# A change to a kernel

A Trainium2 kernel in Tile. Each change is traced through the code before it is run; then its result is given, and at the end why.

## The kernel

This version passes the check below. Parts that the changes do not touch are left out, as marked.

~~~python
import math
import numpy as _np
from contextlib import ExitStack
import concourse.bass as bass
import concourse.tile as tile
from concourse import mybir
from concourse.bass import ts
from concourse.masks import make_identity
from concourse._compat import with_exitstack
F32 = mybir.dt.float32
I32 = mybir.dt.int32
BF16 = mybir.dt.bfloat16
# ... lines 13 to 16 left out
P = 128
B = 16
S = 128
D = 256
KC = D // P
G = 4
GB = B // G
TG = GB * S
# ... lines 25 to 27 left out
E0 = 8
# ... lines 29 to 33 left out
VW = 32
# ... lines 35 to 37 left out
SC1 = 512 // P
NC1 = RC1 + SC1
NGRP = 4
EPG = E1 // NGRP
TOP1 = 4
NEG = -1.0e30
# ... lines 44 to 54 stand in the diff
    nc = tc.nc
    sync = nc.sync
    cst = ctx.enter_context(tc.tile_pool(name="cst", bufs=1))
    res = ctx.enter_context(tc.tile_pool(name="res", bufs=1))
    ident = cst.tile([P, P], F32, name="ident")
    make_identity(nc, ident)
    mhalf = cst.tile([P, B], F32, name="mhalf")
    nc.gpsimd.memset(mhalf, -0.5)
    caus = cst.tile([P, P], F32, name="caus")
    nc.gpsimd.memset(caus, 0.0)
    nc.gpsimd.affine_select(
        out=caus, in_=caus, compare_op=ALU.is_ge, fill=NEG, base=0,
        pattern=[[1, P]], channel_multiplier=-1,
    )
    def head_mask(name, nh, dh, val):
        t = cst.tile([P, nh], F32, name=name)
        nc.gpsimd.memset(t, val)
        nc.gpsimd.affine_select(
            out=t, in_=t, compare_op=ALU.is_ge, fill=0.0, base=0,
            pattern=[[-dh, nh]], channel_multiplier=1,
        )
        nc.gpsimd.affine_select(
            out=t, in_=t, compare_op=ALU.is_ge, fill=0.0, base=dh - 1,
            pattern=[[dh, nh]], channel_multiplier=-1,
# ... lines 79 to 83 left out
    def rev_iota(name, n):
        t = cst.tile([P, n], F32, name=name)
        nc.gpsimd.iota(
            t, pattern=[[-1, n]], base=n, channel_multiplier=0,
            allow_small_or_imprecise_dtypes=True,
        )
        return t
    rev8 = rev_iota("rev8", E0)
    before = cst.tile([P, P], BF16, name="before")
    nc.gpsimd.memset(before, 1.0)
    nc.gpsimd.affine_select(
        out=before, in_=before, compare_op=ALU.is_ge, fill=0.0, base=-1,
        pattern=[[1, P]], channel_multiplier=-1,
    )
    onesb = cst.tile([P, P], BF16, name="onesb")
    nc.gpsimd.memset(onesb, 1.0)
    pcol = cst.tile([P, 1], F32, name="pcol")
    nc.gpsimd.iota(pcol, pattern=[[0, 1]], base=0, channel_multiplier=1, allow_small_or_imprecise_dtypes=True)
# ... lines 102 to 113 stand in the diff
        iota16, pattern=[[1, E1]], base=0, channel_multiplier=0, allow_small_or_imprecise_dtypes=True
    )
    lower = cst.tile([P, NGRP, NGRP], F32, name="lower")
    nc.gpsimd.memset(lower, 1.0)
    nc.gpsimd.affine_select(
        out=lower, in_=lower, compare_op=ALU.is_ge, fill=0.0, base=-1,
        pattern=[[1, NGRP], [-1, NGRP]], channel_multiplier=0,
    )
    x_g = [res.tile([P, GB, D], F32, name=f"x{g}") for g in range(G)]
    def new_xnT(g):
        return res.tile([P, KC, TG], F32, tag="xnT", name="xnT", bufs=4)
    def tok(ap, g):
        return ap[g * GB : (g + 1) * GB].rearrange("b s d -> s b d")
    def bc(ap, shape):
        return ap.unsqueeze(len(shape) - 1).to_broadcast(shape)
    def pick_first_max(pool, l3, n, rev, rows, key):
        m = pool.tile([P, rows], F32, tag=key + "m", name=key + "m")
        nc.vector.tensor_reduce(m, l3, AX.X, ALU.max)
        sc = pool.tile([P, rows, n], F32, tag=key + "s", name=key + "s")
# ... lines 133 to 141 left out
    dr = ctx.enter_context(tc.tile_pool(name="dr", bufs=1, space=bass.MemoryType.DRAM))
    wp = ctx.enter_context(tc.tile_pool(name="w0", bufs=1))
    w0_stack = ExitStack()
    s2c = w0_stack.enter_context(tc.tile_pool(name="s2c", bufs=1))
    s2 = w0_stack.enter_context(tc.tile_pool(name="s2", bufs=2))
    s2p = w0_stack.enter_context(tc.tile_pool(name="s2p", bufs=1, space=PSUM))
    st1_stack = ExitStack()
    s1c = st1_stack.enter_context(tc.tile_pool(name="s1c", bufs=1))
    s1 = st1_stack.enter_context(tc.tile_pool(name="s1", bufs=2))
# ... lines 151 to 193 left out
    def load_shared(e):
# ... lines 195 to 201 left out
        shw.append((w13[:, 0], w13[:, 1], w2))
# ... lines 203 to 205 left out
    sync.dma_start(out=rw1, in_=a["L1_ffn_router_w_T"].rearrange("(c p) e -> p c e", p=P))
    rb1 = wp.tile([P, E1], F32, name="rb1")
    sync.dma_start(out=rb1, in_=a["L1_ffn_correction_bias"].partition_broadcast(P))
    m_d = [dr.tile([P, S], F32, name=f"m_d{g}") for g in range(G)]
# ... lines 210 to 220 stand in the diff
    tx0, tx1, tf0, tf1 = (gt[:, i : i + 1] for i in range(4))
    nc.vector.tensor_scalar(lsg, lsg, tx0, None, ALU.mult)
    tf1h = cst.tile([P, 1], F32, name="tf1h")
# ... lines 224 to 232 left out
    nc.vector.tensor_tensor(
        bkm, bc(bk, [P, KC, 2]), hpar.unsqueeze(1).to_broadcast([P, KC, 2]), ALU.mult
# ... lines 235 to 240 left out
    def ln_stats(key, pool):
        g = key[1]
        mv = pool.tile([P, GB, 2], F32, name="ln_mv")
        rs = pool.tile([P, GB], F32, name="ln_rs")
        ln_g[key] = (mv, rs)
        for t in range(GB):
            st = pool.tile([P, 6], F32, name="ln_st1")
            nc.vector.bn_stats(st, x_g[g][:, t, :])
# ... lines 249 to 259 stand in the diff
    def ln_turn(key, pr, psum):
        if pr == 0:
            xnT_g[key] = new_xnT(key[1])
        xn = ln_g.pop((key, pr))
        tp = psum.tile([P, KC, 2, P], F32, tag="tp", name="ln_tp", bufs=2)
        for i in range(2):
            for c in range(KC):
                nc.tensor.transpose(tp[:, c, i, :], xn[:, i, ts(c, P)], ident)
        nc.scalar.copy(xnT_g[key][:, :, ts(pr, 2 * P)], tp.rearrange("p c i s -> p c (i s)"))
    def apply1(g, pr):
        ln_apply((1, g), pr, s1.tile([P, 2, D], F32, tag="xn", name="xn"))
    def apply2(g, pr):
        t = g * GB + 2 * pr
        xn = s2.tile([P, 2, D], F32, tag="xn2", name="xn2", bufs=3)
        ln_apply((2, g), pr, xn)
        sync.dma_start(out=xn_d.rearrange("(t p) d -> p t d", p=P)[:, t : t + 2, :], in_=xn)
    def gate_proj(g):
        ps = s2p.tile([P, 2, P], F32, tag="tp", name="gps", bufs=2)
# ... lines 278 to 309 left out
        mt = s2p.tile([P, 2, P], F32, tag="tp", name="mt", bufs=2)
# ... lines 311 to 317 left out
    def k_proj(g, o):
# ... lines 319 to 323 left out
        kz = s1.tile([P, 2, TG], F32, tag="kst", name="kst")
# ... lines 325 to 361 left out
    def mlstm_scores(b, q):
# ... lines 363 to 367 left out
        for c in range(KC):
            for j in range(2):
                rows = ts(2 * q + j, DH0)
# ... lines 371 to 379 left out
        hp = s2p.tile([P, NH0 // 2, S], F32, tag="tp", name="hp", bufs=2)
# ... lines 381 to 392 left out
        pb = s2p.tile([P, NH0, 2 * DH0], F32, tag="tp", name="pb", bufs=2)
# ... lines 394 to 412 left out
    def mlstm_close(b):
# ... lines 414 to 416 left out
        xt = x_g[g][:, i, :]
# ... lines 418 to 439 left out
    def shared_down(g, e, t):
        yp = s2p.tile([P, D], F32, tag="e", name="yp", bufs=4)
        for f in range(HC0):
            nc.tensor.matmul(
                yp, sh_g[g, e * HC0 + f][:, ts(t, P)], shw[e][2][:, f, :], start=(f == 0), stop=(f == HC0 - 1)
            )
        xt = x_g[g][:, t, :]
        nc.vector.tensor_tensor(xt, yp, xt, ALU.add)
# ... lines 448 to 450 left out
    lg = s2c.tile([P, B, E0], F32, name="lg0")
    def logits0(g):
        ps = s2p.tile([P, GB, E0], F32, tag="tp", name="r0ps", bufs=2)
        for i in range(GB):
            for c in range(KC):
                nc.tensor.matmul(
                    ps[:, i, :], xnT_g[2, g][:, c, ts(i, P)], rw0[:, c, :], start=(c == 0), stop=(c == KC - 1)
                )
# ... lines 459 to 468 stand in the diff
        nc.vector.scalar_tensor_tensor(lg, oh1, NEG, lg, ALU.mult, ALU.add)
        m2, oh2 = pick_first_max(s2c, lg, E0, rev8, B, "pb")
        ohb = s2c.tile([P, B * E0], BF16, name="ohb")
        nc.vector.tensor_tensor(
            ohb.rearrange("p (t e) -> p t e", e=E0), oh1, oh2, ALU.add
        )
        yield
        pre = s2p.tile([P, B, E0], F32, tag="qp0", name="pre")
        nc.tensor.matmul(pre.rearrange("p t e -> p (t e)"), before, ohb, start=True, stop=True)
        tot = s2p.tile([P, B, E0], F32, tag="qp1", name="tot")
        nc.tensor.matmul(tot.rearrange("p t e -> p (t e)"), onesb, ohb, start=True, stop=True)
        yield
        tt = s2c.tile([P, E0, B], F32, name="tt")
        nc.vector.tensor_copy(tt, tot.rearrange("p t e -> p e t"))
        inc = s2c.tile([P, E0, B], F32, name="inc")
        nc.vector.tensor_tensor_scan(
            inc.rearrange("p e t -> p (e t)"), segm.rearrange("p e t -> p (e t)"),
# ... lines 486 to 492 left out
        end = s2c.tile([P, E0], F32, name="end")
        nc.vector.tensor_tensor_scan(end, onesf, ntf, 0.0, ALU.mult, ALU.add)
        nc.vector.tensor_tensor(ntf, end, ntf, ALU.subtract)
        yield
        nc.vector.tensor_tensor(inc, inc, tt, ALU.subtract)
        nc.vector.scalar_tensor_tensor(
            inc, bc(ntf, [P, E0, B]), float(P), inc, ALU.mult, ALU.add
        )
        slot = s2c.tile([P, B, E0], F32, name="slot")
        nc.vector.tensor_tensor(slot, pre, inc.rearrange("p e t -> p t e"), ALU.add)
        tp = s2p.tile([P, 2, NT0], F32, tag="e", name="tok", bufs=4)
        los = []
        def add_tokens(n, lo, hi):
            for t in range(B // 2):
                nc.tensor.matmul(
                    tp.rearrange("p k i -> p (k i)"), lo[:, t, :],
                    hi[:, n % 2 * B // 2 + t].rearrange("p k i -> p (k i)"),
                    start=(n == 0 and t == 0), stop=(n == 3 and t == B // 2 - 1),
                )
        for j, oh in enumerate((oh1, oh2)):
            pr = s2c.tile([P, B, E0], F32, tag=("pas", "pbs")[j], name=f"pr{j}")
# ... lines 514 to 522 stand in the diff
            yield
            hi = s2c.tile([P, B, 2, NT0], BF16, name=f"hi{j}")
            nc.vector.tensor_tensor(
                hi[:, :, 1, :], tidx[:, 0:NT0].unsqueeze(1).to_broadcast([P, B, NT0]), bc(qf, [P, B, NT0]), ALU.is_equal
# ... lines 527 to 533 stand in the diff
                lo = s2c.tile([P, B // 2, P], BF16, tag="lo", name="lo", bufs=2)
                nc.vector.tensor_tensor(
                    lo, tidx.unsqueeze(1).to_broadcast([P, B // 2, P]), bc(sf[:, ts(q, B // 2)], [P, B // 2, P]),
                    ALU.is_equal,
                )
                if los:
                    add_tokens(*los.pop())
                los.append((2 * j + q, lo, hi))
# ... lines 542 to 550 stand in the diff
            cm, bc(tidx[:, 0:NT0], [P, NT0, E0]), end.unsqueeze(1).to_broadcast([P, NT0, E0]), ALU.is_ge
        )
        ef = s2c.tile([P, NT0], F32, name="ef")
        nc.vector.tensor_reduce(ef, cm, AX.X, ALU.add)
        nc.vector.tensor_scalar(ef, ef, float(E0 - 1), float(WROW), ALU.min, ALU.mult)
        nc.vector.tensor_copy(ei, ef)
        yield
        e2, w1 = wt_j[1], wt_j[0]
        nc.vector.tensor_tensor(e2, m2, m1, ALU.subtract)
        nc.scalar.activation(e2, e2, AF.Exp)
        nc.vector.tensor_scalar(w1, e2, 1.0, None, ALU.add)
# ... lines 562 to 578 stand in the diff
            out=mb, in_=a["mask_BxSxS2_ff1"][g * GB : (g + 1) * GB].rearrange("b q k -> q b k")
        )
        nc.gpsimd.tensor_scalar(mb, mb, -1.0, 1.0, ALU.mult, ALU.add)
        nc.gpsimd.tensor_scalar(mb, mb, 10000.0, 0.0, ALU.mult, ALU.add)
        masks[g] = mb
    units = {}
    def at(step, place, *fs):
        units.setdefault((step, place), []).extend(fs)
    def run(step, place):
        for f, *args in units.pop((step, place), ()):
            f(*args)
    r0 = route0()
    def pump0(n):
        for _ in range(n):
            next(r0, None)
    NB = G * GB
    ENG = {nc.tensor.engine, nc.vector.engine, nc.scalar.engine, nc.gpsimd.engine}
    for g in range(G):
        s0 = GB * g
        k1, k2 = (1, g), (2, g)
        s0 = GB * g - (g > 0)
# ... lines 600 to 607 left out
        s0 = GB * g
# ... lines 609 to 639 left out
    with tc.manual_schedule(engines=ENG):
        for b in range(-4, last + 1):
# ... lines 642 to 649 left out
            if 0 <= b < NB:
                mlstm_scores(b, 1)
            if 0 <= b - 1 < NB:
                mlstm_values(b - 1)
            if 0 <= b + 1 < NB:
                mlstm_decay(b + 1, 0)
            if 0 <= b - 2 < NB:
                mlstm_close(b - 2)
            run(b, 1)
            if 0 <= b - 1 < NB:
                mlstm_back(b - 1)
            if 0 <= b + 1 < NB:
                mlstm_decay(b + 1, 1)
            run(b, 2)
            if 0 <= b + 2 < NB:
                mlstm_load(b + 2)
            if b == NB + 1:
                st1_stack.close()
                we = we_stack.enter_context(tc.tile_pool(name="we", bufs=1))
                w1e = we.tile([P, E0 * WROW], F32, name="w1e")
                w3e = we.tile([P, E0 * WROW], F32, name="w3e")
                w2e = we.tile([P, E0 * WROW], F32, name="w2e")
                for e in range(E0):
                    for w_, n in ((w1e, "w1"), (w3e, "w3"), (w2e, "w2")):
                        src = a[f"L0_ffn_{n}_T"][e].rearrange("(c p) f -> p c f", p=P)
                        sync.dma_start(
                            out=w_[:, ts(e, WROW)].rearrange("p (c f) -> p c f", f=src.shape[2]), in_=src
                        )
    assert not units
    def tile_load(i):
        xt = s2.tile([P, D], F32, tag="xt", name="xt", bufs=4)
        nc.gpsimd.indirect_dma_start(
            out=xt, out_offset=None,
            in_=xn_d[:, :], in_offset=bass.IndirectOffsetOnAxis(ap=ti[:, i : i + 1], axis=0),
            bounds_check=B * S - 1,
        )
# ... lines 686 to 693 stand in the diff
            nc.tensor.transpose(tp[:, c, :], xt[:, ts(c, P)], ident)
        xT = s2.tile([P, KC, P], F32, tag="xT", name="xT", bufs=3)
        nc.vector.tensor_copy(xT, tp)
        return xT
    def tile_up(i, xT):
        ev = nc.values_load(
            ei[0:1, i : i + 1], engines=[mybir.EngineType.PE], min_val=0, max_val=(E0 - 1) * WROW,
            skip_runtime_bounds_check_because="a count of at most E0 - 1, times WROW",
# ... lines 702 to 704 left out
        for w_, ps in ((w1e, gp), (w3e, up)):
            for c in range(KC):
                nc.tensor.matmul(
                    ps, xT[:, c, :], w_[:, bass.ds(ev + c * HID0, HID0)],
                    start=(c == 0), stop=(c == KC - 1),
                )
        sg = s2.tile([P, HID0], F32, tag="sg", name="tsg")
        nc.scalar.activation(sg, gp, AF.Silu)
        h = s2.tile([P, HID0], F32, tag="hT", name="h", bufs=6)
        nc.vector.tensor_tensor(h, up, sg, ALU.mult)
        return i, ev, h
    def tile_down(i, ev, h):
        tp = s2p.tile([P, HC0, P], F32, tag="tp", name="htp", bufs=2)
        for f in range(HC0):
            nc.tensor.transpose(tp[:, f, :], h[:, ts(f, P)], ident)
        hT = s2.tile([P, HC0, P], F32, tag="hT", name="thT", bufs=6)
        nc.scalar.copy(hT, tp)
        yp = s2p.tile([P, D], F32, tag=f"qp{i % 2}", name="typ")
        for f in range(HC0):
            nc.tensor.matmul(
                yp, hT[:, f, :], w2e[:, bass.ds(ev + f * D, D)], start=(f == 0), stop=(f == HC0 - 1)
# ... lines 726 to 736 stand in the diff
    sync.dma_start(out=va0, in_=va_d[0][:, 0:2])
    kz_g[0], va_g[0, 0] = kz0, va0
    mb0 = wp.tile([P, GB, S], F32, name="mb0")
# ... lines 740 to 747 stand in the diff
        cur = tile_up(i, xTs.pop(0))
        if i + 2 < NT0:
            xTs.append(tile_in(i + 2))
        if pend is not None:
            tile_down(*pend)
# ... lines 753 to 766 stand in the diff
            if f:
                add0(f - 1, yg[f - 1])
        add0(GB - 1, yg[GB - 1])
        ln_stats(("q", 0), s2)
        shared_down(g, 0, 0)
        shared_down(g, 0, 1)
        for pr in range(2):
            ln_apply(("q", 0), pr, s2.tile([P, 2, D], F32, tag="sg", name="xn_q"))
# ... lines 775 to 777 left out
    w4 = ctx.enter_context(tc.tile_pool(name="w4", bufs=1))
    w3_stack = ExitStack()
    s3 = w3_stack.enter_context(tc.tile_pool(name="s3", bufs=2))
    s3p = w3_stack.enter_context(tc.tile_pool(name="s3p", bufs=1, space=PSUM))
    def load_k(g):
        kz_g[g] = s3.tile([P, KC, 2, TG], F32, tag="kz", name="kz")
        sync.dma_start(out=kz_g[g], in_=kz_d[g])
    def load_va(g, pr):
        va_g[g, pr] = s3.tile([P, 2, NH1, VW], F32, tag="va", name="va", bufs=3)
        sync.dma_start(out=va_g[g, pr], in_=va_d[g][:, 2 * pr : 2 * pr + 2])
    def new_mask():
        return s3.tile([P, GB, S], F32, tag="mb", name="mb")
    load_va(0, 1)
    wsh = wp.tile([P, 2, KC, SC1 * P], F32, tag="w130", name="wsh")
    wsg, wsu = wsh[:, 0], wsh[:, 1]
    wsd = wp.tile([P, SC1, D], F32, tag="w20", name="wsd")
    wgu = w4.tile([P, KC * NGRP * 2 * GW], F32, name="wgu")
    wrd = w4.tile([P, RC1 * D], F32, name="wrd")
    def load_ws(t, n):
        sync.dma_start(out=t, in_=a[f"L1_ffn_shared_{n}_w_T"].rearrange("(c p) f -> p c f", p=P))
    def load_w(c):
        for j, n in enumerate(("gate", "up")):
            src = a[f"L1_ffn_{n}_w_T"].rearrange("(c p) (g f) -> p c g f", p=P, g=NGRP)
            dst = wgu.rearrange("p (c g j f) -> p c g j f", c=KC, g=NGRP, j=2)
            sync.dma_start(out=dst[:, c, :, j, :], in_=src[:, c])
    def load_wd():
        sync.dma_start(
# ... lines 805 to 812 stand in the diff
        return s3p.tile([P, TG], F32, tag="e", name=name, bufs=2)
    qT_g, route_g = {}, {}
    sc_b, mx_b, cp_b, pT_b = {}, {}, {}, {}
    def q_proj(g, o):
        if o == 0:
            qT_g[g] = s3.tile([P, KC, TG], F32, tag="qT", name="qT")
        ps = big("qps")
        for c in range(KC):
            nc.tensor.matmul(
                ps, wq[:, c, ts(o, P)], xnT_g["q", g][:, c, :], start=(c == 0), stop=(c == KC - 1)
# ... lines 823 to 826 left out
    def scores(b):
        g, i = divmod(b, GB)
        mx_b[b] = s3.tile([P, NH1], F32, tag="mx", name="mx", bufs=3)
        sp = [s3p.tile([P, KC, 2, S], F32, tag=f"sp{r}", name=f"sp{r}") for r in range(NR)]
        for c in range(KC):
            for r in range(NR):
                rows = ts(r, VW)
# ... lines 834 to 852 left out
    def turn(b, r):
        sc = sc_b.pop((b, r))
        tp = s3p.tile([P, HQ, S], F32, tag="tp", name="tp", bufs=2)
# ... lines 856 to 860 left out
    def values(b):
        g, i = divmod(b, GB)
        cp = s3p.tile([P, NR, S], F32, tag="tp", name="cp", bufs=2)
# ... lines 864 to 870 left out
        cT = s3.tile([P, NR, S], F32, tag="cT", name="cT")
        nc.scalar.copy(cT, cp)
        cp_b[b] = cT
    def close(b):
        g, i = divmod(b, GB)
        cT = cp_b.pop(b)
        pv = s3p.tile([P, NH1, VW], F32, tag="tp", name="pv", bufs=2)
# ... lines 878 to 886 left out
        xt = x_g[g][:, i, :]
        nc.gpsimd.tensor_tensor(xt, xt, o.rearrange("p h d -> p (h d)"), ALU.add)
    hs_g = {}
    def shared4_gate(g, f):
        gp = big("sgp")
        for c in range(KC):
            nc.tensor.matmul(
                gp, wsg[:, c, ts(f, P)], xnT_g["m", g][:, c, :], start=(c == 0), stop=(c == KC - 1)
            )
        th = s3.tile([P, TG], F32, tag="th", name="th")
        nc.scalar.activation(th, gp, AF.Tanh, scale=0.5)
        hs_g[g, f] = (th, gp)
    def shared4_up(g, f):
        up = big("sup")
        for c in range(KC):
            nc.tensor.matmul(
                up, wsu[:, c, ts(f, P)], xnT_g["m", g][:, c, :], start=(c == 0), stop=(c == KC - 1)
            )
        th, gp = hs_g[g, f]
        h = s3.tile([P, TG], F32, tag="hs4", name="hs4", bufs=5)
        nc.vector.scalar_tensor_tensor(h, th, 1.0, gp, ALU.add, ALU.mult)
        nc.vector.tensor_tensor(h, h, up, ALU.mult)
        hs_g[g, f] = h
    def shared4_down(g, t):
        yp = big("yps")[:, 0:D]
        for f in range(SC1):
            nc.tensor.matmul(
                yp, hs_g[g, f][:, ts(t, P)], wsd[:, f, :], start=(f == 0), stop=(f == SC1 - 1)
            )
        xt = x_g[g][:, t, :]
        nc.vector.scalar_tensor_tensor(xt, yp, tf1h, xt, ALU.mult, ALU.add)
    def route4(g):
        xnT = xnT_g["m", g]
        ps = big("r1ps")[:, 0 : GB * E1].rearrange("p (t e) -> p t e", t=GB)
        for i in range(GB):
            for c in range(KC):
# ... lines 923 to 931 stand in the diff
        nc.vector.tensor_scalar(scr, scr, 1.0, None, ALU.add)
        nc.vector.reciprocal(scr, scr)
        sb = s3.tile([P, GB, E1], F32, name="sb")
        nc.vector.tensor_tensor(sb, scr, rb1.unsqueeze(1).to_broadcast([P, GB, E1]), ALU.add)
        yield
# ... lines 937 to 948 left out
        yield
# ... lines 950 to 970 left out
        yield
# ... lines 972 to 975 left out
        nc.vector.tensor_tensor(
            oh, if8.unsqueeze(3).to_broadcast(shp),
            iota16.unsqueeze(1).unsqueeze(1).to_broadcast(shp), ALU.is_equal,
        )
        nc.vector.tensor_reduce(sb, oh.rearrange("p t k e -> p t e k"), AX.X, ALU.max)
        yield
        nc.vector.tensor_tensor(scr, scr, sb, ALU.mult)
        den = s3.tile([P, GB], F32, name="den")
        nc.vector.tensor_reduce(den, scr, AX.X, ALU.add)
        nc.vector.tensor_scalar(den, den, 1e-20, None, ALU.add)
# ... lines 986 to 994 stand in the diff
            pc, sel.unsqueeze(2).to_broadcast(shp), lower.unsqueeze(1).to_broadcast(shp), ALU.mult
        )
        pn = s3.tile([P, BH, NGRP], F32, name="pn", bufs=1)
        nc.vector.tensor_reduce(pn.rearrange("p t g -> p (t g)"), pc.rearrange("p t g h -> p (t g) h"), AX.X, ALU.add)
        selb = s3.tile([P, BH * NGRP], BF16, name="selb", bufs=1)
        nc.vector.tensor_copy(selb, sel.rearrange("p t g -> p (t g)"))
        yield
        n_ = BH * NGRP
        pt = big("pre1")
        pre = pt[:, 0:n_]
        nc.tensor.matmul(pre, before, selb, start=True, stop=True)
        tot = pt[:, n_ : 2 * n_]
        nc.tensor.matmul(tot, onesb, selb, start=True, stop=True)
        yield
        oh = [s3.tile([P, BH, NGRP], F32, name=f"oh1_{j}", bufs=1) for j in range(2)]
        nc.vector.scalar_tensor_tensor(oh[0], pn, 0.0, sel, ALU.is_equal, ALU.mult)
        nc.vector.tensor_tensor(oh[1], sel, oh[0], ALU.subtract)
        tt = s3.tile([P, NGRP, BH], F32, name="tt1", bufs=1)
# ... lines 1013 to 1019 stand in the diff
        nt = s3.tile([P, NGRP], I32, name="nt1", bufs=1)
        nc.vector.tensor_scalar(nt, inc[:, :, BH - 1], float(P - 1), None, ALU.add)
        nc.vector.tensor_scalar(nt, nt, 7, None, ALU.logical_shift_right)
        ntf = s3.tile([P, NGRP], F32, name="ntf1", bufs=1)
        nc.vector.tensor_copy(ntf, nt)
        end = s3.tile([P, NGRP], F32, name="end1", bufs=1)
        nc.vector.tensor_tensor_scan(end, onesf[:, 0:NGRP], ntf, 0.0, ALU.mult, ALU.add)
        nc.vector.tensor_tensor(ntf, end, ntf, ALU.subtract)
        yield
        nc.vector.tensor_tensor(inc, inc, tt, ALU.subtract)
        nc.vector.scalar_tensor_tensor(inc, bc(ntf, [P, NGRP, BH]), float(P), inc, ALU.mult, ALU.add)
        slot = s3.tile([P, BH, NGRP], F32, name="slot1", bufs=1)
# ... lines 1032 to 1085 stand in the diff
            wg, xt[:, D:XR].rearrange("p (g e) -> p e g", g=NGRP),
            og_h[hf][:, i, :].unsqueeze(1).to_broadcast([P, EPG, NGRP]), ALU.mult,
        )
        w = s3.tile([P, EPG], F32, tag="wt1", name="wt1", bufs=4)
        tp = s3p.tile([P, KC, P], F32, tag="tp", name="xtp1", bufs=2)
        for c in range(KC):
            nc.tensor.transpose(tp[:, c, :], xt[:, ts(c, P)], ident)
        xT = s3.tile([P, HQ, S], F32, tag="pT", name="xT1", bufs=4)[:, 0:KC, :]
        nc.vector.tensor_copy(xT, tp)
# ... lines 1095 to 1101 stand in the diff
            skip_runtime_bounds_check_because="a count of at most NGRP - 1, times the width of a group",
        )
        gu = s3p.tile([P, TG], F32, tag=f"sp{n % 2}", name="gu1")
        for c in range(KC):
            nc.tensor.matmul(
                gu, xT[:, c, :], wgu[:, bass.ds(ev + c * NGRP * 2 * GW, 2 * GW)],
                start=(c == 0), stop=(c == KC - 1),
            )
        th = s3.tile([P, HQ * S], F32, tag="sc", name="th1", bufs=7)[:, 0:GW]
        nc.scalar.activation(th, gu[:, 0:GW], AF.Silu)
        for e in range(EPG):
            nc.scalar.activation(th[:, ts(e, H1)], th[:, ts(e, H1)], AF.Copy, scale=w[:, e : e + 1])
        h = s3.tile([P, HQ * S], F32, tag="sc", name="h1", bufs=7)[:, 0:GW]
# ... lines 1115 to 1121 stand in the diff
        for f in range(2):
            nc.tensor.transpose(tp[:, f, :], h[:, ts(f, P)], ident)
        hT = s3.tile([P, HQ, S], F32, tag="sc", name="hT1", bufs=7)[:, 0:2, :]
# ... lines 1125 to 1131 stand in the diff
        for f in range(2):
# ... lines 1133 to 1176 stand in the diff
        for _ in range(n):
            next(route_g[g], None)
    def pump_sort(hf, n=1):
        if ("s", hf) not in route_g:
            route_g["s", hf] = sort4(hf)
        for _ in range(n):
            next(route_g["s", hf], None)
    for g in range(G):
# ... lines 1185 to 1191 stand in the diff
        else:
            n = 3 * (s0 - 3) + 2 * (g == 1)
            at(*divmod(n, 3), (ln_stats, q, s3))
            at(*divmod(n + 1, 3), (apply3, q, 0))
            at(*divmod(n + 2, 3), (ln_turn, q, 0, s3p), (apply3, q, 1))
            at(*divmod(n + 3, 3), (ln_turn, q, 1, s3p))
        at(s0 - 1, 0, (q_proj, g, 0))
        at(s0 - 1, 1, (q_proj, g, 1))
        if g == G - 1:
            break
        at(s0 + 5, 2, (ln_stats, m, s3))
        at(s0 + 6, 0, (apply3, m, 0))
        at(s0 + 6, 1, (ln_turn, m, 0, s3p), (apply3, m, 1))
        at(s0 + 6, 2, (ln_turn, m, 1, s3p))
        at(s0 + 7, 0, (shared4_gate, g, 0))
        at(s0 + 7, 1, (pump, g))
        at(s0 + 7, 2, (pump, g, 2))
        at(s0 + 8, 0, (pump, g, 2))
        at(s0 + 8, 1, (pump, g, 2))
        at(s0 + 8, 2, (pump, g))
        n = 3 * (s0 + 7) + 1
        for f in range(SC1):
            at(*divmod(n + 2 * f, 3), (shared4_up, g, f))
            if f + 1 < SC1:
                at(*divmod(n + 2 * f + 1, 3), (shared4_gate, g, f + 1))
        n += 2 * SC1
        for t in range(0, GB, 2):
            at(*divmod(n + t // 2 - 1, 3), (shared4_down, g, t), (shared4_down, g, t + 1))
    for b, f in enumerate(
# ... lines 1221 to 1244 stand in the diff
                if 0 < b < NB:
                    load_va(b // GB, 1)
            if b >= 0 and b // GB + 1 < G:
# ... lines 1248 to 1254 left out
            old = b - 1 if 0 < b <= NB else None
            sp = scores(b) if 0 <= b < NB else None
            if 0 <= b - 2 < NB:
                values(b - 2)
            for hf in range(2):
                if old is not None:
# ... lines 1261 to 1263 left out
                    if sp:
                        softmax(b, r, sp[r])
                run(b, hf)
# ... lines 1267 to 1293 stand in the diff
def _gate_cols(v):
    w = _t(v)
    return _np.concatenate([w, w, _np.zeros((w.shape[0], 16), w.dtype)], axis=1)
def _gate_rows(v):
    return _np.tile(_np.concatenate([v, v, _np.zeros(16, v.dtype)]), GB)
def _heads(v):
    w = v.reshape(v.shape[:-1] + (4, KC, 2, DH1))
    return w.swapaxes(-4, -3).reshape(v.shape)
_LAYOUT = {
    "x": ("x", None),
    "ctx_1024": ("ctx_1024", None),
    "ctx_T": ("ctx_1024", lambda v: v.reshape(B * S, D).T),
# ... lines 1306 to 1356 left out
~~~

## The check

Each version is built for the chip and then run in the instruction-level simulator with its race detector on. The run must end, and the outputs must be finite and agree with the reference within bounds. A version can fail by a data race, a semaphore race, a deadlock, NaN or inf, wrong values, a read of memory that it has not written, or a refusal by the build. The simulator fills memory that was never written with NaN and refuses most reads of bytes that still belong to an earlier tile. Tile gives a tile its slot at its first write; tiles of one tag take their slots in the order in which the code first writes them, while other ready work may be reordered; a deadlock over slots is found when the kernel is built. The race detector takes semaphore waits and drains, with what follows from them, as order. Queue order serves between TensorE's matmuls and transposes, except in the row-tile case below; on another engine it does not order a compute instruction's write after an earlier compute instruction's read, whatever the distance. It also counts as data races, when nothing orders them, two engines on one PSUM bank and 32-partition quadrant, reads included; two matmuls from different row tiles of one tiling mode into one bank and quadrant; and two Pool instructions in which different Q7 cores both read or both write the same 16 partitions, the cores being counted from each operand's start partition. A wait on an engine's compute instruction covers its earlier compute instructions. Most reads of SBUF or PSUM bytes last written under another tensor's name are refused, padding included.

## Change 1, to the kernel above

~~~diff
--- before.py
+++ after.py
@@ -44,11 +44,10 @@
 NT0 = (2 * B * S + E0 * (P - 1)) // P
 NS0 = NT0 * P
 WROW = KC * HID0
-NHF = 2
-BH = B // NHF
+PARTS = ((0, B - GB), (B - GB, GB))
 GW = EPG * H1
-NT1 = (2 * BH * S + NGRP * (P - 1)) // P
-NS1 = NT1 * P
+NT1 = [(2 * n * S + NGRP * (P - 1)) // P for _, n in PARTS]
+NY = 3 * B * S
 XR = D + E1
 @with_exitstack
 def flamingo_kernel(ctx: ExitStack, tc: tile.TileContext, a: dict, out: bass.AP):
@@ -102,12 +101,19 @@
     segm = cst.tile([P, E0, B], F32, name="segm")
     nc.gpsimd.memset(segm, 1.0)
     nc.gpsimd.memset(segm[:, :, 0:1], 0.0)
-    segm1 = cst.tile([P, NGRP, BH], F32, name="segm1")
-    nc.gpsimd.memset(segm1, 1.0)
-    nc.gpsimd.memset(segm1[:, :, 0:1], 0.0)
+    segm1 = []
+    for h, (_, n) in enumerate(PARTS):
+        t = cst.tile([P, NGRP, n], F32, name=f"segm1_{h}")
+        nc.gpsimd.memset(t, 1.0)
+        nc.gpsimd.memset(t[:, :, 0:1], 0.0)
+        segm1.append(t)
     tidx = cst.tile([P, P], F32, name="tidx")
     nc.gpsimd.iota(
         tidx, pattern=[[1, P]], base=0, channel_multiplier=0, allow_small_or_imprecise_dtypes=True
+    )
+    spare = cst.tile([P, NT0], F32, name="spare")
+    nc.gpsimd.iota(
+        spare, pattern=[[P, NT0]], base=NY, channel_multiplier=1, allow_small_or_imprecise_dtypes=True
     )
     iota16 = cst.tile([P, E1], F32, name="iota16")
     nc.gpsimd.iota(
@@ -210,11 +216,9 @@
     xn_d = dr.tile([B * S, D], F32, name="xn_d")
     kz_d = [dr.tile([P, KC, 2, TG], F32, name=f"kz_d{g}") for g in range(G)]
     va_d = [dr.tile([P, GB, NH1, VW], F32, name=f"va_d{g}") for g in range(G)]
-    ys_d = dr.tile([NS0, D], F32, name="ys_d")
-    xs1_d = [dr.tile([NS1, XR], F32, name=f"xs1_{h}") for h in range(NHF)]
-    ys1_d = [dr.tile([NS1, D], F32, name=f"ys1_{h}") for h in range(NHF)]
-    zero = cst.tile([P, XR], F32, name="zero")
-    nc.gpsimd.memset(zero, 0.0)
+    y0_d = dr.tile([NY + NS0, D], F32, name="y0_d")
+    xr_d = [dr.tile([n * S, XR], F32, name=f"xr_d{h}") for h, (_, n) in enumerate(PARTS)]
+    y1_d = [dr.tile([NY + n * P, D], F32, name=f"y1_d{h}") for h, n in enumerate(NT1)]
     onesf = cst.tile([P, E0], F32, name="onesf")
     nc.gpsimd.memset(onesf, 1.0)
     nc.scalar.activation(gt, gt, AF.Tanh)
@@ -249,11 +253,11 @@
             nc.vector.bn_aggr(mv[:, t, :], st)
         nc.gpsimd.tensor_scalar(rs, mv[:, :, 1], LN_EPS, None, ALU.add)
         nc.gpsimd.tensor_tensor(rs, rs, mhalf[:, 0:GB], ALU.pow)
-    def ln_apply(key, pr, xn):
+    def ln_apply(key, pr, xn, eng=nc.vector):
         mv, rs = ln_g[key]
         for i in range(2):
             t = 2 * pr + i
-            nc.vector.tensor_scalar(
+            eng.tensor_scalar(
                 xn[:, i, :], x_g[key[1]][:, t, :], mv[:, t, 0:1], rs[:, t : t + 1], ALU.subtract, ALU.mult
             )
         ln_g[key, pr] = xn
@@ -459,10 +463,19 @@
         nc.vector.tensor_tensor(
             lg[:, ts(g, GB), :], ps, rb0.unsqueeze(1).to_broadcast([P, GB, E0]), ALU.add
         )
-    si_j = [cst.tile([P, B], I32, name=f"si{j}") for j in range(2)]
     wt_j = [cst.tile([P, B], F32, name=f"wt{j}") for j in range(2)]
     ei = s2c.tile([P, NT0], I32, name="ei")
     ti = s2c.tile([P, NT0], I32, name="ti")
+    di = s2c.tile([P, NT0], I32, name="di")
+    def slot_tokens(pool, tp, n, ti, di, key):
+        tf = pool.tile([P, n], F32, name=key + "tf")
+        nc.vector.tensor_scalar(tf, tp[:, 1, :], float(P), None, ALU.mult)
+        nc.vector.tensor_tensor(tf, tf, tp[:, 0, :], ALU.add)
+        nc.vector.tensor_copy(ti, tf)
+        nc.vector.tensor_scalar(ti, ti, B * S - 1, None, ALU.bitwise_and)
+        none = pool.tile([P, n], F32, name=key + "no")
+        nc.vector.scalar_tensor_tensor(none, tf, 0.0, spare[:, 0:n], ALU.is_equal, ALU.mult)
+        nc.vector.tensor_tensor(di, none, tf, ALU.add)
     def route0():
         m1, oh1 = pick_first_max(s2c, lg, E0, rev8, B, "pa")
         yield
@@ -514,9 +527,9 @@
             nc.vector.tensor_tensor(pr, oh, slot, ALU.mult)
             sf = s2c.tile([P, B], F32, name=f"sf{j}")
             nc.vector.tensor_reduce(sf, pr, AX.X, ALU.add)
-            nc.vector.tensor_copy(si_j[j], sf)
             qi = s2c.tile([P, B], I32, name=f"qi{j}")
-            nc.vector.tensor_scalar(qi, si_j[j], 7, None, ALU.logical_shift_right)
+            nc.vector.tensor_copy(qi, sf)
+            nc.vector.tensor_scalar(qi, qi, 7, None, ALU.logical_shift_right)
             qf = s2c.tile([P, B], F32, name=f"qf{j}")
             nc.vector.tensor_copy(qf, qi)
             nc.vector.scalar_tensor_tensor(sf, qf, -float(P), sf, ALU.mult, ALU.add)
@@ -527,7 +540,7 @@
             )
             nc.vector.tensor_scalar(hi[:, :, 0, :], hi[:, :, 1, :], pcol, None, ALU.mult)
             nc.vector.tensor_tensor(
-                hi[:, :, 1, :], hi[:, :, 1, :], bc(tidx[:, 0:B], [P, B, NT0]), ALU.mult
+                hi[:, :, 1, :], hi[:, :, 1, :], bc(tidx[:, B + j * B : B + j * B + B], [P, B, NT0]), ALU.mult
             )
             yield
             for q in range(2):
@@ -542,9 +555,7 @@
                 yield
         add_tokens(*los.pop())
         yield
-        tf = s2c.tile([P, NT0], F32, name="tf")
-        nc.vector.tensor_scalar(tf, tp[:, 1, :], float(P), None, ALU.mult)
-        nc.vector.tensor_tensor(ti, tf, tp[:, 0, :], ALU.add)
+        slot_tokens(s2c, tp, NT0, ti, di, "s0")
         yield
         cm = s2c.tile([P, NT0, E0], F32, name="cm")
         nc.vector.tensor_tensor(
@@ -562,17 +573,19 @@
         nc.vector.reciprocal(w1, w1)
         nc.vector.tensor_scalar(w1, w1, tf0, None, ALU.mult)
         nc.vector.tensor_tensor(e2, e2, w1, ALU.mult)
-    def gather0(b, j, yg):
-        nc.gpsimd.indirect_dma_start(
-            out=yg, out_offset=None,
-            in_=ys_d[:, :], in_offset=bass.IndirectOffsetOnAxis(ap=si_j[j][:, b : b + 1], axis=0),
-            bounds_check=NS0 - 1,
-        )
-        return yg
+    def by_token(y_d, b):
+        return y_d[B * S : NY].rearrange("(j t p) d -> t p j d", j=2, p=P)[b]
     def add0(b, yg):
         xt = x_g[b // GB][:, b % GB, :]
         for j in range(2):
-            nc.vector.scalar_tensor_tensor(xt, yg[j], wt_j[j][:, b : b + 1], xt, ALU.mult, ALU.add)
+            nc.vector.scalar_tensor_tensor(xt, yg[:, j, :], wt_j[j][:, b : b + 1], xt, ALU.mult, ALU.add)
+    def put_rows(y_d, ys, idx, i, key):
+        ins = nc.gpsimd.indirect_dma_start(
+            out=y_d[:, :], out_offset=bass.IndirectOffsetOnAxis(ap=idx[:, i : i + 1], axis=0),
+            in_=ys, in_offset=None, bounds_check=y_d.shape[0] - 1,
+        )
+        tc.declare_no_dep(ins.ins, group=key, reason="rows are distinct")
+        tc.add_to_no_dep_group(key, ins.ins)
     kz_g, va_g, masks = {}, {}, {}
     def load_mask(g, mb):
         sync.dma_start(
@@ -686,8 +699,8 @@
         xt_i[i] = xt
     xt_i = {}
     def tile_in(i):
-        if i + 2 < NT0:
-            tile_load(i + 2)
+        if i + 3 < NT0:
+            tile_load(i + 3)
         xt = xt_i.pop(i)
         tp = s2p.tile([P, KC, P], F32, tag="tp", name="xtp", bufs=2)
         for c in range(KC):
@@ -726,11 +739,7 @@
             )
         ys = s2.tile([P, D], F32, tag="ys", name="ys")
         nc.vector.tensor_copy(ys, yp)
-        sync.dma_start(out=ys_d[ts(i, P), :], in_=ys)
-    for h in range(NHF):
-        sync.dma_start(
-            out=xs1_d[h].rearrange("(t p) d -> p t d", p=P), in_=zero.unsqueeze(1).to_broadcast([P, NT1, XR])
-        )
+        put_rows(y0_d, ys, di, i, "rows0")
     kz0 = wp.tile([P, KC, 2, TG], F32, tag="w131", name="kz0")
     sync.dma_start(out=kz0, in_=kz_d[0])
     va0 = wp.tile([P, 2, NH1, VW], F32, tag="w21", name="va0")
@@ -740,8 +749,8 @@
     load_mask(0, mb0)
     wq = wp.tile([P, KC, D], F32, name="wq")
     sync.dma_start(out=wq, in_=a["L1_xattn_Wq_T"].rearrange("(c p) o -> p c o", p=P))
-    tile_load(0)
-    tile_load(1)
+    for i in range(3):
+        tile_load(i)
     xTs = [tile_in(0), tile_in(1)]
     pend = None
     for i in range(NT0):
@@ -753,14 +762,12 @@
         pend = cur
     tile_down(*pend)
     we_stack.close()
-    with tc.manual_schedule(engines=ENG):
+    with tc.manual_schedule(engines=ENG | {sync.engine}):
         g = G - 1
         yg = {}
         for b in range(GB):
-            yg[b] = [
-                gather0(b, 0, s2.tile([P, D], F32, tag="xt", name="yg", bufs=4)),
-                gather0(b, 1, s2.tile([P, 2, D], F32, tag="xn2", name="yg", bufs=3)[:, 0, :]),
-            ]
+            yg[b] = (s2, s2c)[b % 2].tile([P, 2, D], F32, tag=("xn2", "lo")[b % 2], name="yg", bufs=(3, 2)[b % 2])
+            sync.dma_start(out=yg[b], in_=by_token(y0_d, b))
         for f in range(HC0):
             shared_gate(g, f)
             shared_up(g, f)
@@ -805,8 +812,11 @@
             out=wrd.rearrange("p (c o) -> p c o", c=RC1),
             in_=a["L1_ffn_down_w"].rearrange("(c p) o -> p c o", p=P),
         )
-    xr_h = [w4.tile([P, BH, XR], F32, name=f"xr{h}") for h in range(NHF)]
-    sel_h = [w4.tile([P, BH, NGRP], F32, name=f"sel{h}") for h in range(NHF)]
+    sel_h = [w4.tile([P, n, NGRP], F32, name=f"sel{h}") for h, (_, n) in enumerate(PARTS)]
+    xr_g = {}
+    def part(g):
+        h = int(g * GB >= PARTS[1][0])
+        return h, g * GB - PARTS[h][0]
     NR = P // VW
     HQ = NH1 // NR
     def big(name):
@@ -923,9 +933,9 @@
                 nc.tensor.matmul(
                     ps[:, i, :], xnT[:, c, ts(i, P)], rw1[:, c, :], start=(c == 0), stop=(c == KC - 1)
                 )
-        hf, t0 = divmod(g * GB, BH)
+        hf, t0 = part(g)
         scr = s3.tile([P, GB, E1], F32, name="scr")
-        rows = xr_h[hf][:, t0 : t0 + GB, D:XR]
+        rows = xr_g[g][:, :, D:XR]
         sel = sel_h[hf][:, t0 : t0 + GB, :]
         nc.scalar.activation(scr, ps, AF.Exp, scale=-1.0)
         yield
@@ -986,9 +996,13 @@
         nc.vector.reciprocal(den, den)
         nc.vector.tensor_scalar(den, den, tf1, None, ALU.mult)
         nc.vector.tensor_tensor(rows, scr, bc(den, [P, GB, E1]), ALU.mult)
-    idx_h, ei_h, og_h = {}, {}, {}
+        sync.dma_start(
+            out=xr_d[hf][t0 * S : (t0 + GB) * S, :].rearrange("(t p) d -> p t d", p=P), in_=xr_g[g]
+        )
+    ti_h, di_h, ei_h, og_h = {}, {}, {}, {}
     def sort4(hf):
         sel = sel_h[hf]
+        BH, NT = PARTS[hf][1], NT1[hf]
         shp = [P, BH, NGRP, NGRP]
         pc = s3.tile(shp, F32, tag="so4", name="pc", bufs=1)
         nc.vector.tensor_tensor(
@@ -1013,7 +1027,7 @@
         nc.vector.tensor_copy(tt, tot.rearrange("p (t g) -> p g t", g=NGRP))
         inc = s3.tile([P, NGRP, BH], F32, name="inc1", bufs=1)
         nc.vector.tensor_tensor_scan(
-            inc.rearrange("p e t -> p (e t)"), segm1.rearrange("p e t -> p (e t)"),
+            inc.rearrange("p e t -> p (e t)"), segm1[hf].rearrange("p e t -> p (e t)"),
             tt.rearrange("p e t -> p (e t)"), 0.0, ALU.mult, ALU.add,
         )
         yield
@@ -1032,54 +1046,82 @@
         nc.vector.tensor_tensor(
             slot, pre.rearrange("p (t g) -> p t g", g=NGRP), inc.rearrange("p e t -> p t e"), ALU.add
         )
-        idx = []
+        yield
+        ohs = []
         for j in range(2):
             pr = s3.tile([P, BH, NGRP], F32, tag="pr1", name="pr1", bufs=1)
             nc.vector.tensor_tensor(pr, oh[j], slot, ALU.mult)
             sf = s3.tile([P, BH], F32, name="sf1", bufs=1)
             nc.vector.tensor_reduce(sf, pr, AX.X, ALU.add)
-            si = w4.tile([P, BH], I32, name=f"si1_{hf}{j}")
-            nc.vector.tensor_copy(si, sf)
-            idx.append(si)
+            qi = s3.tile([P, BH], I32, name="qi1", bufs=1)
+            nc.vector.tensor_copy(qi, sf)
+            nc.vector.tensor_scalar(qi, qi, 7, None, ALU.logical_shift_right)
+            qf = s3.tile([P, BH], F32, name="qf1", bufs=1)
+            nc.vector.tensor_copy(qf, qi)
+            nc.vector.scalar_tensor_tensor(sf, qf, -float(P), sf, ALU.mult, ALU.add)
+            yield
             if j == 0:
-                yield
-        idx_h[hf] = idx
-        yield
-        cm = s3.tile([P, NT1, NGRP], F32, name="cm1", bufs=1)
+                his = s3.tile([P, 2, BH, 2, NT], BF16, tag="qT", name="hi1")
+                los = s3.tile([P, 2, BH, P], BF16, tag="kz", name="lo1")
+            hi, lo = his[:, j], los[:, j]
+            nc.vector.tensor_tensor(
+                hi[:, :, 1, :], tidx[:, 0:NT].unsqueeze(1).to_broadcast([P, BH, NT]), bc(qf, [P, BH, NT]), ALU.is_equal
+            )
+            nc.vector.tensor_scalar(hi[:, :, 0, :], hi[:, :, 1, :], pcol, None, ALU.mult)
+            nc.vector.tensor_tensor(
+                hi[:, :, 1, :], hi[:, :, 1, :], bc(tidx[:, B + j * B : B + j * B + BH], [P, BH, NT]), ALU.mult
+            )
+            yield
+            nc.vector.tensor_tensor(
+                lo, tidx.unsqueeze(1).to_broadcast([P, BH, P]), bc(sf, [P, BH, P]), ALU.is_equal
+            )
+            ohs.append((lo, hi))
+            yield
+        tp = big("tok1")[:, 0 : 2 * NT].rearrange("p (k i) -> p k i", k=2)
+        for j, (lo, hi) in enumerate(ohs):
+            for t in range(BH):
+                nc.tensor.matmul(
+                    tp.rearrange("p k i -> p (k i)"), lo[:, t, :], hi[:, t].rearrange("p k i -> p (k i)"),
+                    start=(j == 0 and t == 0), stop=(j == 1 and t == BH - 1),
+                )
+        ti_h[hf] = w4.tile([P, NT], I32, name=f"ti1_{hf}")
+        di_h[hf] = w4.tile([P, NT], I32, name=f"di1_{hf}")
+        slot_tokens(s3, tp, NT, ti_h[hf], di_h[hf], "s1")
+        yield
+        cm = s3.tile([P, NT, NGRP], F32, name="cm1", bufs=1)
         nc.vector.tensor_tensor(
-            cm, bc(tidx[:, 0:NT1], [P, NT1, NGRP]), end.unsqueeze(1).to_broadcast([P, NT1, NGRP]), ALU.is_ge
-        )
-        ef = s3.tile([P, NT1], F32, name="ef1", bufs=1)
+            cm, bc(tidx[:, 0:NT], [P, NT, NGRP]), end.unsqueeze(1).to_broadcast([P, NT, NGRP]), ALU.is_ge
+        )
+        ef = s3.tile([P, NT], F32, name="ef1", bufs=1)
         nc.vector.tensor_reduce(ef, cm, AX.X, ALU.add)
         nc.vector.tensor_scalar(ef, ef, float(NGRP - 1), None, ALU.min)
-        og = w4.tile([P, NT1, NGRP], F32, name=f"og1_{hf}")
+        og = w4.tile([P, NT, NGRP], F32, name=f"og1_{hf}")
         nc.vector.tensor_tensor(
-            og, bc(ef, [P, NT1, NGRP]), iota16[:, 0:NGRP].unsqueeze(1).to_broadcast([P, NT1, NGRP]), ALU.is_equal
+            og, bc(ef, [P, NT, NGRP]), iota16[:, 0:NGRP].unsqueeze(1).to_broadcast([P, NT, NGRP]), ALU.is_equal
         )
         og_h[hf] = og
         nc.vector.tensor_scalar(ef, ef, float(2 * GW), None, ALU.mult)
-        ei = w4.tile([P, NT1], I32, name=f"ei1_{hf}")
+        ei = w4.tile([P, NT], I32, name=f"ei1_{hf}")
         nc.vector.tensor_copy(ei, ef)
         ei_h[hf] = ei
-    def scatter(hf, t, j):
-        ins = nc.gpsimd.indirect_dma_start(
-            out=xs1_d[hf][:, :],
-            out_offset=bass.IndirectOffsetOnAxis(ap=idx_h[hf][j][:, t : t + 1], axis=0),
-            in_=xr_h[hf][:, t, :], in_offset=None, bounds_check=NS1 - 1,
-        )
-        tc.declare_no_dep(ins.ins, group=f"scatter1_{hf}", reason="slots are distinct")
-        tc.add_to_no_dep_group(f"scatter1_{hf}", ins.ins)
+    NT = sum(NT1)
+    def tile_of(n):
+        return (0, n) if n < NT1[0] else (1, n - NT1[0])
     xt_i, xT_i, h_i, hT_i = {}, {}, {}, {}
     def tile_load(n):
-        if n < NHF * NT1:
-            hf, i = divmod(n, NT1)
-            xt = s3.tile([P, XR], F32, tag="xt1", name="xt1", bufs=3)
-            sync.dma_start(out=xt, in_=xs1_d[hf][ts(i, P), :])
+        if n < NT:
+            hf, i = tile_of(n)
+            xt = s3.tile([P, XR], F32, tag="xt1", name="xt1", bufs=4)
+            nc.gpsimd.indirect_dma_start(
+                out=xt, out_offset=None,
+                in_=xr_d[hf][:, :], in_offset=bass.IndirectOffsetOnAxis(ap=ti_h[hf][:, i : i + 1], axis=0),
+                bounds_check=PARTS[hf][1] * S - 1,
+            )
             xt_i[n] = xt
     def tile_in(n):
-        if n >= NHF * NT1:
+        if n >= NT:
             return
-        hf, i = divmod(n, NT1)
+        hf, i = tile_of(n)
         xt = xt_i.pop(n)
         wg = s3.tile([P, EPG, NGRP], F32, tag="wg1", name="wg1", bufs=4)
         nc.gpsimd.tensor_tensor(
@@ -1095,7 +1137,7 @@
         nc.vector.tensor_reduce(w, wg, AX.X, ALU.add)
         xT_i[n] = (xT, w)
     def tile_up(n):
-        hf, i = divmod(n, NT1)
+        hf, i = tile_of(n)
         xT, w = xT_i.pop(n)
         ev = nc.values_load(
             ei_h[hf][0:1, i : i + 1], engines=[mybir.EngineType.PE], min_val=0, max_val=(NGRP - 1) * 2 * GW,
@@ -1115,7 +1157,7 @@
         nc.vector.tensor_tensor(h, gu[:, GW : 2 * GW], th, ALU.mult)
         h_i[n] = (ev, h)
     def tile_turn(n):
-        if not 0 <= n < NHF * NT1:
+        if not 0 <= n < NT:
             return
         ev, h = h_i.pop(n)
         tp = s3p.tile([P, 2, P], F32, tag="tp", name="htp1", bufs=2)
@@ -1125,7 +1167,7 @@
         nc.scalar.copy(hT, tp)
         hT_i[n] = (ev, hT)
     def tile_down(n):
-        if not 0 <= n < NHF * NT1:
+        if not 0 <= n < NT:
             return
         ev, hT = hT_i.pop(n)
         yp = s3p.tile([P, TG], F32, tag=f"sp{2 + n % 2}", name="yp1")[:, 0:D]
@@ -1133,44 +1175,46 @@
             nc.tensor.matmul(
                 yp, hT[:, f, :], wrd[:, bass.ds(ev + f * D, D)], start=(f == 0), stop=(f == 1)
             )
-        ys = s3.tile([P, NR * S], F32, tag="cT", name="ys1")[:, 0:D]
+        ys = s3.tile([P, D], F32, tag="ys1", name="ys1", bufs=3)
         nc.vector.tensor_copy(ys, yp)
-        hf, i = divmod(n, NT1)
-        sync.dma_start(out=ys1_d[hf][ts(i, P), :], in_=ys)
+        hf, i = tile_of(n)
+        put_rows(y1_d[hf], ys, di_h[hf], i, f"rows1_{hf}")
     def tile_step(n):
         if n == 0:
-            for k in range(3):
+            for k in range(4):
                 tile_load(k)
             tile_in(0)
             tile_in(1)
-        tile_load(n + 3)
-        if n < NHF * NT1:
+        if n < NT:
             tile_up(n)
         tile_down(n - 2)
         tile_turn(n - 1)
         tile_in(n + 2)
-    def gather(hf, t):
-        b = hf * BH + t
+        tile_load(n + 4)
+    def add1(b):
+        yg = y_b.pop(b)
         xt = x_g[b // GB][:, b % GB, :]
         for j in range(2):
-            yg = s3.tile([P, D], F32, tag="yg1", name="yg1", bufs=5)
-            nc.gpsimd.indirect_dma_start(
-                out=yg, out_offset=None,
-                in_=ys1_d[hf][:, :], in_offset=bass.IndirectOffsetOnAxis(ap=idx_h[hf][j][:, t : t + 1], axis=0),
-                bounds_check=NS1 - 1,
-            )
-            nc.vector.tensor_tensor(xt, xt, yg, ALU.add)
+            nc.vector.tensor_tensor(xt, xt, yg[:, j, :], ALU.add)
     def apply3(key, pr):
         if key[0] == "m":
-            hf, t0 = divmod(key[1] * GB + 2 * pr, BH)
-            ln_apply(key, pr, xr_h[hf][:, t0 : t0 + 2, 0:D])
+            if pr == 0:
+                xr_g[key[1]] = s3.tile([P, GB, XR], F32, tag="xr", name="xr")
+            ln_apply(key, pr, xr_g[key[1]][:, 2 * pr : 2 * pr + 2, 0:D], nc.gpsimd)
         else:
-            ln_apply(key, pr, s3.tile([P, 2, D], F32, name="ln_xn2", bufs=2))
-    yg_b = {}
-    def gather_b(b):
-        yg_b[b] = [gather0(b, j, s3.tile([P, D], F32, tag="yg1", name="yg0", bufs=5)) for j in range(2)]
+            ln_apply(key, pr, s3.tile([P, 2, D], F32, name="ln_xn2", bufs=2), nc.gpsimd)
+    y_b = {}
+    def read_y(y_d, b):
+        y_b[b] = s3.tile([P, 2, D], F32, tag="yg1", name="yg", bufs=4)
+        sync.dma_start(out=y_b[b], in_=by_token(y_d, b if y_d is y0_d else b - PARTS[part(b // GB)[0]][0]))
     def add_b(b):
-        add0(b, yg_b.pop(b))
+        yg = y_b.pop(b)
+        xt = x_g[b // GB][:, b % GB, :]
+        for j in range(2):
+            nc.gpsimd.tensor_scalar(yg[:, j, :], yg[:, j, :], wt_j[j][:, b : b + 1], None, ALU.mult)
+            nc.gpsimd.tensor_tensor(xt, xt, yg[:, j, :], ALU.add)
+    def put_out(g):
+        sync.dma_start(out=tok(out, g), in_=x_g[g])
     def pump(g, n=1):
         if g not in route_g:
             route_g[g] = route4(g)
@@ -1185,7 +1229,7 @@
         q, m, s0 = ("q", g), ("m", g), GB * g
         for i in range(GB if g else 0):
             p = 3 * (s0 - 5) + i - 1 + 2 * (g == 1)
-            at(*divmod(p, 3), (gather_b, s0 + i))
+            at(*divmod(p, 3), (read_y, y0_d, s0 + i))
             at(*divmod(p + (4 if g == 1 else 2), 3), (add_b, s0 + i))
         if g == 0:
             at(-1, 0, (ln_turn, q, 0, s3p), (ln_turn, q, 1, s3p))
@@ -1221,24 +1265,27 @@
         ((load_ws, wsg, "gate"), (load_ws, wsu, "up"), (load_ws, wsd, "down"), (load_w, 0), (load_w, 1), (load_wd,))
     ):
         at(1 + b, 2, f)
-    at(13, 0, (pump_sort, 0, 1))
-    at(13, 1, (pump_sort, 0, 2))
-    at(13, 2, (pump_sort, 0, 2))
-    at(14, 0, (pump_sort, 0, 2))
-    at(14, 1, (pump_sort, 0, 2))
-    for k in range(BH):
-        at(14 + (k + 2) // 3, (k + 2) % 3, (scatter, 0, k, 0), (scatter, 0, k, 1))
+    at(16, 2, (pump_sort, 0, 1))
+    for p, n in ((51, 3), (52, 3), (53, 3), (54, 2), (55, 2)):
+        at(*divmod(p, 3), (pump_sort, 0, n))
     m = ("m", G - 1)
     at(GB * G + 1, 2, (ln_stats, m, s3))
     hooks = {
         0: [(apply3, m, 0), (apply3, m, 1)], 1: [(ln_turn, m, 0, s3p), (ln_turn, m, 1, s3p)],
         2: [(pump, G - 1, 1)], 3: [(pump, G - 1, 2)], 4: [(pump, G - 1, 2)], 5: [(pump, G - 1, 2)],
-        6: [(pump, G - 1, 1), (pump_sort, 1, 1)], 7: [(pump_sort, 1, 2)], 8: [(pump_sort, 1, 2)],
-        9: [(pump_sort, 1, 4)],
+        6: [(pump, G - 1, 1), (pump_sort, 1, 1)],
     }
-    for k in range(BH):
-        hooks[10 + k] = [(scatter, 1, k, 0), (scatter, 1, k, 1)]
-        hooks[NT1 + 4 + k] = [(gather, 0, k)]
+    for k in range(7):
+        hooks[7 + k] = [(pump_sort, 1, 2)]
+    for f in range(SC1):
+        hooks.setdefault(8 + 4 * f, []).append((shared4_gate, G - 1, f))
+        hooks.setdefault(10 + 4 * f, []).append((shared4_up, G - 1, f))
+    n = NT1[0] + 4
+    for b in range(PARTS[0][1]):
+        hooks.setdefault(n + b // 2, []).append((read_y, y1_d[0], b))
+        hooks.setdefault(n + 1 + b // 2, []).append((add1, b))
+        if b % GB == GB - 1:
+            hooks[n + 1 + b // 2].append((put_out, b // GB))
     with tc.manual_schedule(engines=ENG | {sync.engine}):
         for b in range(-1, NB + 3):
             if b >= 0 and b % GB == 0:
@@ -1267,27 +1314,20 @@
             if 0 <= b - 2 < NB:
                 close(b - 2)
             run(b, 2)
-    with tc.manual_schedule(engines=ENG):
-        for i in range(NHF * NT1 + 2):
+    with tc.manual_schedule(engines=ENG | {sync.engine}):
+        for i in range(NT + 2):
             tile_step(i)
-            for f, *args in hooks.get(i, ()):
+            for f, *args in hooks.pop(i, ()):
                 f(*args)
-        g, k = G - 1, 0
-        for f in range(SC1):
-            shared4_gate(g, f)
-            shared4_up(g, f)
-            if f:
-                gather(1, k)
-                gather(1, k + 1)
-                k += 2
+        assert not hooks and not units
+        g = G - 1
+        for b in range(GB * g, NB):
+            read_y(y1_d[1], b)
         for t in range(GB):
             shared4_down(g, t)
-            if k < BH:
-                gather(1, k)
-                k += 1
-        for hf in range(NHF):
-            for g in range(hf * G // NHF, (hf + 1) * G // NHF):
-                sync.dma_start(out=tok(out, g), in_=x_g[g])
+        for b in range(GB * g, NB):
+            add1(b)
+            sync.dma_start(out=out[b], in_=x_g[g][:, b % GB, :])
     w3_stack.close()
 def _t(v):
     return v.swapaxes(-1, -2)
~~~

### Trace

1. Hunks in order.
   - Constants: `PARTS` is ((0,12),(12,4)), `NT1` is a list, `NY` = 6144.
   - Constant tiles: `segm1` per part, `spare` [128,39]. `zero` goes.
   - DRAM: `y0_d`, `xr_d`, `y1_d` replace `ys_d`, `xs1_d`, `ys1_d`.
   - `ln_apply` takes an engine. `slot_tokens` gives `ti` (source token) and `di` (destination row).
   - `route0` drops `si_j`. `by_token` and `put_rows` replace gathers with scatters.
   - Stage 0 prefetches three tiles. `yg` moves to tags "xn2" and "lo".
   - `route4` stores `xr_g` to DRAM. `sort4` builds slot lists by matmul, with tags "qT", "kz" and PSUM "e".
   - Tile functions: `xt1` has 4 buffers, `ys1` 3, `yg1` 4.
   - Hooks and step places are re-timed, and output is stored per group or per b.

2. Numbers. NT0 = 5112//128 = 39 and NS0 = 4992. NT1[0] = (3072+508)//128 = 27 and NT1[1] = 1532//128 = 11, so NT = 38. Worst padded tiles: sum of ceil(c/128) ≤ (total+4·127)/128, so 27 and 11 suffice.

3. Does the encoding name the right row? `hi[:, :, 1, :]` is multiplied by `tidx[:, B + j * B : ...]`: 16..31 for j=0 and 32..47 for j=1, exact in bf16. `hi[:, :, 0, :]` carries p ≤ 127, also exact. Then tf = 128·(16+16j+t)+p = 2048+2048j+token. The AND with 2047 leaves the token. Token 0, j=0 gives 2048, so tf = 0 means only an empty slot. `none` is then 6144+128i+p, distinct per slot, with largest value 6144+4991 = 11135 in a tensor of 11136 rows. Part 0 tops out at 6144+3455 of 9600 rows, part 1 at 6144+1407 of 7552. Indices and bounds agree.

4. Are all rows read by `by_token` written? `y_d[B*S : NY]` is 4096 rows viewed as j=2, t=16, p=128. Part 0 reads t 0..11 and part 1 t 0..3 after the subtraction in `read_y`. Each (j, token) holds exactly one slot, so each of those rows is written once. Empty slots gather row 0, which is real data.

5. Order of scatters against reads. `put_rows` drops dependencies only inside its group. `tile_down(26)` comes at step 28 and the first `read_y` of `y1_d[0]` in `hooks[31]`. `tile_down(37)` comes at step 39, and the reads of `y1_d[1]` follow the loop. A sync read is outside the group and keeps its dependency on the scatters, as the old read of `xs1_d` did after its no-dep scatters. Empty slots write different addresses, so no pair of scatters overlaps. The Trainium skill warns against repeated destination indices in one indirect DMA; step 3 shows none repeat.

6. Generator counts. `sort4` yields: after `selb`, after the two matmuls, after the scan, after `ntf`, after `slot`, three per j (six), after `slot_tokens`. That is 12 yields and 13 calls. Part 0 gets 1+3+3+3+2+2 = 14, the last at divmod(55,3) = (18,1), inside the range ending at 18. Part 1 gets 1+7·2 = 15, done by hook 13. Its first load, `tile_load(27)`, comes at step 23. At (16,2) the last pump of g=2 was registered before `pump_sort`, so `sel` and `rows` exist. `route4` yields are partly left out. The pump total of 8 is unchanged, and the new store directly follows the final write of `rows`.

7. PSUM tag "e", two buffers. At place 51 = (17,0), `shared4_gate(2,3)` leaves gp alive and then sort calls 2 to 4 leave `pre1` alive. At 52, `shared4_up(2,3)` runs before sort call 5, which reads `pre`. Three tiles are wanted: gp, pre1, sup. Is this a deadlock? The up matmul on TensorE waits for a slot. The next VectorE instruction is `scalar_tensor_tensor(h, th, 1.0, gp, ...)`, which needs only th and gp, not up. The DVE work ahead of it is sort calls 3 and 4, whose inputs are ready. It frees gp, sup takes that slot, and call 5 frees pre1 later. With order fixed per engine there is no cycle. A single global order would block; `manual_schedule(engines=...)` names engines, so per-engine order is the reading taken. In the tail, hook 8 runs calls 4 and 5 before its gate and hook 12 runs 12 and 13 before its gate, so at most two are live.

8. Other slots. "yg1": g=1 reads at p..p+3 and adds from p+4, four live; later groups hold three. `hooks[32]` holds add 0, add 1, read 2, read 3, so at most four. "xt1": four loaded at step 0; `tile_load(4)` follows `tile_in(0)`. Stage 0 "xt": three loaded, `tile_in(0)` loads the fourth first, and `tile_load(4)` follows the transpose of tile 0 in code. "xr": two buffers, reused by g=2 after g=0's store. Final reads of b = 12..15 are four, with `y_b` empty.

9. Borrowed tags. `his` is 2·12·2·27·2 = 2592 B in a 4096 B slot. `los` is 6144 B in 8192 B. Earlier holders end with b=15 scores, before these writes or in the other slot. `yg` in "lo" is 2048 B, equal to the old tile.

10. Space. Freed: xr_h 17408, zero 1088, si1 128, about 18.6 KB. Added in s3: xr 8704, xt1 1088, yg1 3072, ys1 3072, which is 15936, plus roughly 2 KB for the wider sort tiles, `spare`, ti/di and tf/no. The sum does not grow.

11. Engine legality. GpSimd `tensor_scalar` takes `mv` and `rs` pointer scalars, all SBUF. `add_b` likewise. Every operand starts at partition 0, so each Q7 core keeps its own partitions. `slot_tokens` reads PSUM on VectorE, one PSUM tensor per instruction. The integer AND resembles the existing shift immediates. The tok1 matmul is 54 or 22 columns, one bank, and the single start covers all of them.

12. Final adds. `put_out(0..2)` sits at hooks 33, 35, 37 after adds of 3, 7, 11; the loop has 40 steps, so `assert not hooks and not units` holds. `shared4_gate` and `shared4_up` for g=3 end at hook 22, with four `hs4` tiles in five buffers. The downs and adds precede `out[b]`.

13. Weighing: no fault is established. The riskiest new access is the `sup` allocation in tag "e" while `pre1` is live, closed by the VectorE read of gp that does not need `up`. Next is the read through `by_token`, closed by `tf` naming each (j, token) once. The forecast is a pass, with the residual risk a slot deadlock at place 52.

Verdict before the run: it passes the check (chance of passing: 80 in 100).

### Result

The version passed the check.

## Why change 1 passed

A near version was refused by the build:

~~~text
ValueError: I-4251: Engine Pool is invalid for TensorScalarPtr instruction. Must be DVE. A scalar_tensor_tensor runs only on the Vector engine (DVE), and the compiler refuses the program. Use nc.vector.scalar_tensor_tensor
  line 1310, in flamingo_kernel: run(b, 2)
  line 602, in run: f(*args)
  line 1209, in add_b: add0(b, y_b.pop(b), nc.gpsimd)
  line 581, in add0: eng.scalar_tensor_tensor(xt, yg[:, j, :], wt_j[j][:, b : b + 1], xt, ALU.mult, ALU.add)
~~~

From that version to this one (the hunks that bear on the fault; 7 others are left out):

~~~diff
--- before.py
+++ after.py
@@ -575,9 +575,9 @@
         nc.vector.tensor_tensor(e2, e2, w1, ALU.mult)
     def by_token(y_d, b):
-        return y_d[P:NY].rearrange("(j t p) d -> t p j d", j=2, p=P)[b]
-    def add0(b, yg, eng=nc.vector):
+        return y_d[B * S : NY].rearrange("(j t p) d -> t p j d", j=2, p=P)[b]
+    def add0(b, yg):
         xt = x_g[b // GB][:, b % GB, :]
         for j in range(2):
-            eng.scalar_tensor_tensor(xt, yg[:, j, :], wt_j[j][:, b : b + 1], xt, ALU.mult, ALU.add)
+            nc.vector.scalar_tensor_tensor(xt, yg[:, j, :], wt_j[j][:, b : b + 1], xt, ALU.mult, ALU.add)
     def put_rows(y_d, ys, idx, i, key):
         ins = nc.gpsimd.indirect_dma_start(
@@ -1207,5 +1209,9 @@
         sync.dma_start(out=y_b[b], in_=by_token(y_d, b if y_d is y0_d else b - PARTS[part(b // GB)[0]][0]))
     def add_b(b):
-        add0(b, y_b.pop(b), nc.gpsimd)
+        yg = y_b.pop(b)
+        xt = x_g[b // GB][:, b % GB, :]
+        for j in range(2):
+            nc.gpsimd.tensor_scalar(yg[:, j, :], yg[:, j, :], wt_j[j][:, b : b + 1], None, ALU.mult)
+            nc.gpsimd.tensor_tensor(xt, xt, yg[:, j, :], ALU.add)
     def put_out(g):
         sync.dma_start(out=tok(out, g), in_=x_g[g])
~~~

The most exposed new work is `add_b`, the accumulation moved to the Pool queue. The near version passed `nc.gpsimd` into `add0`, whose body ran `eng.scalar_tensor_tensor(...)`. The build stopped with "Engine Pool is invalid for TensorScalarPtr instruction. Must be DVE", naming `add_b` and that line. The rule comes from the message.

This version keeps `add0` on `nc.vector.scalar_tensor_tensor`. In `add_b` it splits the work into `nc.gpsimd.tensor_scalar(yg[:, j, :], yg[:, j, :], wt_j[j][:, b : b + 1], None, ALU.mult)` and `nc.gpsimd.tensor_tensor(xt, xt, yg[:, j, :], ALU.add)`. All operands are SBUF tiles starting at partition 0, so PSUM is not touched and each Q7 core stays on its own partitions.

The data path holds too. The factor 16+16j+t gives tf = 2048+2048j+token. Zero then means only an empty slot, `bitwise_and` recovers the token, and `by_token` starts at `B * S`. Empty slots go to distinct rows from `NY` = 6144, with a last row of 11135 out of 11136.

The near version was refused by the build at `add_b`, so its other differing lines were never simulated. It therefore says nothing on the old row encoding.

On a chip. No chip run of this version is shown, and a pass in the simulator leaves that open.

The trace in hindsight. Step 11 bears on it: it cleared `tensor_scalar` on GpSimd with all operands in SBUF. It passed over `add_b` with "likewise", without naming its `tensor_tensor`, and did not name the fused form as the hazard.

Step 8 is false in "later groups hold three". At the third read's place the first `add_b` was registered earlier, so two `yg1` tiles are live.

Step 7 rested on a guess about `manual_schedule`; the pass settles that no slot cycle exists at place 52. Step 5 rested partly on the old code's behaviour; the clean race check settles that too. Step 6 leaned on left-out `route4` yields. The other counts recompute: 39, 27 and 11 tiles, 13 calls, and 15936 B.

To carry over. When elementwise work moves from VectorE to GpSimd, check each instruction form, not only its operands: a `scalar_tensor_tensor` must stay on VectorE, while `tensor_scalar` followed by `tensor_tensor` built here.
